# A change to a kernel

A Trainium2 kernel in Tile. Each change is traced through the code before it is run; then its result is given, and at the end why.

## The inputs

From the reference program:

~~~python
kernel_name = 'mk_adaln_d1_jaxref_r4_47b42b'
~~~

The reference program's inputs, by name, type and shape:

~~~text
L0_attn_input_: float32 [4, 512, 512]
L0_attn_in_proj_w: float32 [3136, 512]
L0_attn_conv1d_weight: float32 [2048, 1, 4]
L0_attn_conv1d_bias: float32 [2048]
L0_attn_z_bias: float32 [1024]
L0_attn_D: float32 [64]
L0_attn_out_proj_w: float32 [512, 1024]
L0_ffn_weight: float32 [512, 512]
L0_ffn_bias: float32 [512]
L0_c: float32 [4, 512]
L0_wmod: float32 [512, 3072]
~~~

## The kernel

This version passes the check below.

~~~python
from contextlib import ExitStack
from functools import partial
import numpy as np
import concourse.bass as bass
import concourse.tile as tile
from concourse import mybir
from concourse._compat import with_exitstack
from concourse.masks import make_identity
F32 = mybir.dt.float32
AF = mybir.ActivationFunctionType
ALU = mybir.AluOpType
AX = mybir.AxisListType
PSUM = bass.MemoryType.PSUM
P = 128
B, L, DM = 4, 512, 512
DI, NS, NG, NH = 1024, 64, 8, 64
HD = DI // NH
HPG = NH // NG
KS = 4
NCONV = DI + 2 * NG * NS
PROJ = NCONV + DI + NH
CH = 128
T = 256
NHALF = B * L // T
HPB = L // T
NK = DM // P
NKI = DI // P
EPS = 1e-5
SERIES = [1.0 / k for k in range(17, 1, -2)]
@with_exitstack
def adaln_mamba_block(
    ctx: ExitStack,
    tc: tile.TileContext,
    x: bass.AP,
    w_inT: bass.AP,
    conv_w: bass.AP,
    conv_b: bass.AP,
    z_b: bass.AP,
    d_skip: bass.AP,
    w_outT: bass.AP,
    ffn_w: bass.AP,
    ffn_b: bass.AP,
    cT: bass.AP,
    w_mod: bass.AP,
    out: bass.AP,
):
    nc = tc.nc
    mm = nc.tensor.matmul
    def bc(ap, n):
        return ap.unsqueeze(2).to_broadcast([ap.shape[0], ap.shape[1], n])
    def bc_mid(ap, n):
        return ap.unsqueeze(1).to_broadcast([ap.shape[0], n, ap.shape[1]])
    keep = ctx.enter_context(tc.tile_pool(name="keep", bufs=1))
    dram = ctx.enter_context(tc.tile_pool(name="dram", bufs=1, space=bass.MemoryType.DRAM))
    ps = ctx.enter_context(tc.tile_pool(name="ps", bufs=5, space=PSUM))
    wk = ctx.enter_context(tc.tile_pool(name="wk", bufs=2))
    xs_of = {}
    def load_x(h):
        tiles = []
        for j in range(2):
            xt = wk.tile([P, DM], F32, tag="xa", name=f"x_{h}_{j}", bufs=3)
            nc.sync.dma_start(xt, x[h * T + j * CH : h * T + (j + 1) * CH, :])
            tiles.append(xt)
        xs_of[h] = tiles
    load_x(0)
    ident = keep.tile([P, P], F32, name="ident")
    make_identity(nc, ident)
    ones = keep.tile([P, P], F32, name="ones")
    nc.gpsimd.memset(ones, 1.0)
    cum = keep.tile([P, 2, P], F32, name="cum")
    mid, upto = cum[:, 0, :], cum[:, 1, :]
    nc.gpsimd.affine_select(
        out=upto, in_=ones, compare_op=ALU.is_ge, fill=0.0, base=0,
        pattern=[[1, P]], channel_multiplier=-1,
    )
    after = keep.tile([P, P], F32, name="after")
    nc.gpsimd.affine_select(
        out=after, in_=ones, compare_op=ALU.is_gt, fill=0.0, base=0,
        pattern=[[-1, P]], channel_multiplier=1,
    )
    nc.vector.tensor_sub(mid, upto, upto[:, CH // 2 - 1 : CH // 2].to_broadcast([P, P]))
    mhalf = keep.tile([P, 2], F32, name="mhalf")
    nc.gpsimd.memset(mhalf, -0.5)
    NXP = 4
    xpads = []
    for i in range(NXP):
        xp = keep.tile([P, 2, 2 * HPG * 2 * HD], F32, name=f"xpad{i}")
        nc.gpsimd.memset(xp, 0.0)
        xpads.append(xp)
    NE = 4
    decays = []
    for i in range(NE):
        et = keep.tile([P, HPG, CH], F32, name=f"decay{i}")
        nc.gpsimd.memset(et[CH // 2 :, :, 0 : CH // 2], 0.0)
        decays.append(et)
    bgy = ctx.enter_context(tc.tile_pool(name="bgy", bufs=1, space=PSUM))
    gy = bgy.tile([P, 12, CH], F32, name="gy")
    cw = keep.tile([P, NCONV // P, KS], F32, name="cw")
    nc.sync.dma_start(cw, conv_w)
    cb = keep.tile([P, NCONV // P], F32, name="cb")
    nc.sync.dma_start(cb, conv_b)
    zb = keep.tile([P, NKI], F32, name="zb")
    nc.sync.dma_start(zb, z_b)
    dsk = keep.tile([P, NH], F32, name="dsk")
    nc.sync.dma_start(dsk, d_skip.partition_broadcast(P))
    nc.vector.tensor_scalar(cw, cw, 0.5, None, ALU.mult)
    nc.vector.tensor_scalar(cb, cb, 0.5, None, ALU.mult)
    nc.vector.tensor_scalar(zb, zb, 0.5, None, ALU.mult)
    win = keep.tile([P, NK, PROJ], F32, name="win")
    wout = keep.tile([P, NKI, DM], F32, name="wout")
    bwT = keep.tile([P, NK, DM], F32, name="bwT")
    modT = keep.tile([P, 4, NK, B], F32, name="modT")
    gate_d = dram.tile([B, 3, DM], F32, name="gate_d")
    sums_d = dram.tile([NHALF, 2, NH, CH], F32, name="sums_d")
    e_d = dram.tile([NHALF, NH, 2, CH], F32, name="e_d")
    r_d = dram.tile([NHALF, NH, 2, CH], F32, name="r_d")
    w_in_v = w_inT.rearrange("(k p) e -> p k e", p=P)
    def load_win(lo, hi):
        nc.sync.dma_start(win[:, :, lo:hi], w_in_v[:, :, lo:hi])
    ct = keep.tile([P, NK, B], F32, name="ct")
    nc.sync.dma_start(ct, cT)
    wm_v = w_mod.rearrange("(k p) e -> p k e", p=P)
    wms = {}
    def load_wm(t6):
        for k in range(NK):
            wms[t6, k] = wk.tile([P, DM], F32, tag="z", name=f"wm{t6}_{k}", bufs=6)
            nc.sync.dma_start(wms[t6, k], wm_v[:, k, t6 * DM : (t6 + 1) * DM])
    load_wm(1)
    load_win(NCONV + DI, PROJ)
    load_win(DI, DI + NS * NG // 2)
    load_win(DI + NS * NG, NCONV - NS * NG // 2)
    load_win(0, DI // 2)
    sc = keep.tile([P, NK, B], F32, name="sc")
    th0 = keep.tile([P, NK, B], F32, name="th0")
    nc.vector.tensor_scalar(sc, ct, 0.5, None, ALU.mult)
    nc.scalar.activation(th0, sc, AF.Tanh)
    nc.vector.scalar_tensor_tensor(sc, th0, 1.0, sc, ALU.add, ALU.mult)
    def mod_row(t6):
        pg = ps.tile([B, DM], F32, tag="mm", name=f"pg{t6}")
        for k in range(NK):
            mm(pg, sc[:, k, :], wms[t6, k], start=(k == 0), stop=(k == NK - 1))
        return pg
    def mod_cols(t6, slot):
        pg = mod_row(t6)
        row = wk.tile([B, DM], F32, tag="h2", name=f"row{t6}")
        nc.vector.tensor_scalar(row, pg, 1.0 if t6 in (1, 4) else 0.0, None, ALU.add)
        pm = ps.tile([P, NK, B], F32, tag="mm", name=f"pm{t6}")
        for dt in range(NK):
            nc.tensor.transpose(pm[:, dt, :], row[:, dt * P : (dt + 1) * P], ident[:B, :B])
        nc.vector.tensor_copy(modT[:, slot], pm)
    def gate_row(t6, res):
        pg = mod_row(t6)
        g = wk.tile([B, DM], F32, tag="t", name=f"g{t6}", bufs=1)
        sg = wk.tile([B, DM], F32, tag="h2", name=f"sg{t6}")
        ab = wk.tile([B, DM], F32, tag="h2", name=f"ab{t6}")
        nc.vector.tensor_copy(g, pg)
        nc.vector.tensor_scalar(sg, g, 0.0, 2.0, ALU.is_ge, ALU.mult)
        nc.vector.scalar_tensor_tensor(ab, g, -1.0, g, ALU.mult, ALU.max)
        nc.vector.tensor_scalar(ab, ab, 0.25, None, ALU.max)
        nc.vector.scalar_tensor_tensor(res, sg, -1.0, ab, ALU.add, ALU.mult)
    def gates_out():
        grow = wk.tile([B, 3, DM], F32, tag="gates", name="grow", bufs=1)
        brow = wk.tile([B, DM], F32, tag="th", name="brow")
        nc.sync.dma_start(brow, ffn_b.partition_broadcast(B))
        load_wm(2)
        gate_row(2, grow[:, 0, :])
        load_wm(5)
        gate_row(5, grow[:, 1, :])
        nc.vector.tensor_mul(grow[:, 2, :], grow[:, 1, :], brow)
        nc.sync.dma_start(gate_d, grow)
    def late_mod():
        load_wm(4)
        mod_cols(4, 3)
        load_wm(3)
        mod_cols(3, 2)
        nc.sync.dma_start(wout, w_outT.rearrange("(k p) e -> p k e", p=P))
    def signs(o):
        fw = wk.tile([P, DM], F32, tag="h2", name=f"fw{o}")
        nc.sync.dma_start(fw, ffn_w[o * P : (o + 1) * P, :])
        alpha = wk.tile([P, 1], F32, tag="rs1", name=f"alpha{o}")
        nc.vector.tensor_reduce(alpha, fw, AX.X, ALU.add, apply_absolute_value=True)
        nc.vector.tensor_scalar(alpha, alpha, 1.0 / DM, None, ALU.mult)
        sw = wk.tile([P, DM], F32, tag="t", name=f"sw{o}", bufs=1)
        nc.vector.tensor_scalar(sw, fw, 0.0, 2.0, ALU.is_ge, ALU.mult)
        nc.vector.tensor_scalar(sw, sw, -1.0, alpha, ALU.add, ALU.mult)
        nc.vector.tensor_sub(sw, sw, fw)
        nc.vector.tensor_add(sw, sw, fw)
        pt = ps.tile([P, NK, P], F32, tag="mm", name=f"pbw{o}")
        for i in range(NK):
            nc.tensor.transpose(pt[:, i, :], sw[:, i * P : (i + 1) * P], ident)
        nc.scalar.copy(bwT[:, :, o * P : (o + 1) * P], pt)
    mod_cols(1, 1)
    load_wm(0)
    mod_cols(0, 0)
    load_win(DI + NS * NG // 2, DI + NS * NG)
    load_win(NCONV - NS * NG // 2, NCONV)
    load_win(DI // 2, DI)
    load_win(NCONV, NCONV + DI // 2)
    load_win(NCONV + DI // 2, NCONV + DI)
    def layer_norm(tiles, name, into=None):
        n = len(tiles)
        st = wk.tile([P, n, 6], F32, tag=f"st{n}", name=f"st_{name}")
        mv = wk.tile([P, n, 2], F32, tag=f"mv{n}", name=f"mv_{name}")
        rs = wk.tile([P, n], F32, tag=f"rs{n}", name=f"rs_{name}")
        for j, t in enumerate(tiles):
            nc.vector.bn_stats(st[:, j, :], t)
            nc.vector.bn_aggr(mv[:, j, :], st[:, j, :])
        nc.vector.tensor_scalar(rs, mv[:, :, 1], EPS, None, ALU.add)
        nc.gpsimd.tensor_tensor(rs, rs, mhalf[:, :n], ALU.pow)
        for j, t in enumerate(tiles):
            nc.vector.tensor_scalar(
                into[j], t, mv[:, j, 0:1], rs[:, j : j + 1], ALU.subtract, ALU.mult
            )
    H = [dict(B={}, C={}, xt={}, xs={}, bt={}, z={}) for _ in range(NHALF)]
    def f_norm(h):
        H[h]["xn"] = xs_of.pop(h)
        layer_norm(H[h]["xn"], f"a{h}", H[h]["xn"])
    def f_hT(h):
        b = h // HPB
        hT = wk.tile([P, NK, KS - 1 + T], F32, tag="hT", name=f"hT_{h}")
        if h % HPB == 0:
            nc.gpsimd.memset(hT[:, :, 0 : KS - 1], 0.0)
        else:
            nc.gpsimd.tensor_copy(hT[:, :, 0 : KS - 1], H[h - 1]["hT"][:, :, T:])
        for d2 in range(NK // 2):
            pt = ps.tile([P, 2, T], F32, tag="mm", name=f"phT_{h}_{d2}")
            for q in range(2):
                dt = 2 * d2 + q
                for j in range(2):
                    nc.tensor.transpose(
                        pt[:, q, j * CH : (j + 1) * CH], H[h]["xn"][j][:, dt * P : (dt + 1) * P], ident
                    )
            for q in range(2):
                dt = 2 * d2 + q
                nc.scalar.activation(
                    hT[:, dt, KS - 1 :], pt[:, q, :], AF.Identity,
                    bias=modT[:, 0, dt, b : b + 1], scale=modT[:, 1, dt, b : b + 1],
                )
        H[h]["hT"] = hT
    def f_dt(h):
        hT = H[h]["hT"]
        W = 2 * NH
        def small(tag, bufs=1):
            return wk.tile([P, W], F32, tag=tag, name=f"{tag}_{h}", bufs=bufs)
        pa = ps.tile([P, W], F32, tag="mm", name=f"pa_{h}")
        for c in range(2):
            for k in range(NK):
                mm(pa[:, c * NH : (c + 1) * NH], hT[:, k, KS - 1 + c * CH : KS - 1 + (c + 1) * CH],
                   win[:, k, NCONV + DI :], start=(k == 0), stop=(k == NK - 1))
        u, r, s, q, acc, relu = (small(n) for n in ("du", "dr", "ds", "dq", "da", "dl"))
        nc.vector.tensor_scalar(relu, pa, 0.0, None, ALU.max)
        nc.scalar.activation(u, pa, AF.Abs)
        nc.scalar.activation(u, u, AF.Exp, scale=-1.0)
        nc.vector.tensor_scalar(r, u, 2.0, None, ALU.add)
        nc.vector.reciprocal(r, r)
        nc.vector.tensor_mul(s, u, r)
        nc.vector.tensor_mul(q, s, s)
        nc.vector.tensor_scalar(acc, q, SERIES[0], None, ALU.mult)
        for cf in SERIES[1:]:
            nc.vector.scalar_tensor_tensor(acc, acc, cf, q, ALU.add, ALU.mult)
        nc.vector.scalar_tensor_tensor(acc, acc, 1.0, s, ALU.add, ALU.mult)
        nc.vector.scalar_tensor_tensor(acc, acc, 2.0, relu, ALU.mult, ALU.add)
        ndt = small("ndt", 2)
        nc.vector.tensor_scalar(ndt, acc, -1.0, None, ALU.mult)
        drdt = small("drdt")
        nc.vector.reciprocal(r, acc)
        nc.vector.tensor_mul(
            drdt.rearrange("p (c h) -> p c h", c=2), r.rearrange("p (c h) -> p c h", c=2), bc_mid(dsk, 2)
        )
        H[h].update(ndt=ndt, drdt=drdt)
    def f_sums(h):
        W = 2 * NH
        ndt, drdt = H[h]["ndt"], H[h]["drdt"]
        with tc.issue_after(H[h]["last"]):
            f_sums_products(h, W, ndt, drdt)
    def f_sums_products(h, W, ndt, drdt):
        pe = ps.tile([P, 2, W], F32, tag="mm", name=f"pe_{h}")
        mm(pe[:, 0, :], after, ndt, start=True, stop=True)
        mm(pe[:, 1, :], ones, ndt, start=True, stop=True)
        ed = wk.tile([P, W], F32, tag="ed", name=f"ed_{h}")
        nc.scalar.activation(ed, pe[:, 0, :], AF.Exp)
        dec = wk.tile([P, NG, HPG], F32, tag="dec", name=f"dec_{h}")
        for r in range(2):
            part = slice(r * NS, (r + 1) * NS)
            nc.scalar.activation(
                dec[part], pe[part, 1, :].rearrange("p (j r h) -> p j r h", r=2, h=HPG)[:, :, r, :], AF.Exp
            )
        pc = ps.tile([NH, 2, 2, CH], F32, tag="mm", name=f"pc_{h}")
        for c in range(2):
            mm(pc[:, c], ndt[:, c * NH : (c + 1) * NH], cum, start=True, stop=True)
        sh = wk.tile([NH, 2, CH], F32, tag="hd", name=f"sh_{h}")
        nc.vector.tensor_copy(sh, pc[:, :, 0, :])
        nc.sync.dma_start(sums_d[h].rearrange("c h s -> h c s"), sh)
        es = wk.tile([NH, 2, CH], F32, tag="hd", name=f"es_{h}")
        nc.scalar.activation(es, pc[:, :, 1, :], AF.Exp)
        nc.sync.dma_start(e_d[h], es)
        pn = ps.tile([P, W], F32, tag="mm", name=f"pn_{h}")
        for c in range(2):
            nc.tensor.transpose(pn[:, c * NH : (c + 1) * NH], sh[:, c, :], ident[:NH, :NH])
        st = wk.tile([P, W], F32, tag="st", name=f"st_{h}")
        nc.vector.tensor_scalar(st, pn, -1.0, None, ALU.mult)
        pr = ps.tile([NH, 2, CH], F32, tag="mm", name=f"pr_{h}")
        for c in range(2):
            nc.tensor.transpose(pr[:, c, :], drdt[:, c * NH : (c + 1) * NH], ident)
        rh = wk.tile([NH, 2, CH], F32, tag="hd", name=f"rh_{h}")
        nc.vector.tensor_copy(rh, pr)
        nc.sync.dma_start(r_d[h], rh)
        H[h].update(ed=ed, dec=dec, st=st)
    def proj(pm, h, col, lo):
        for k in range(NK):
            last = mm(pm, win[:, k, col : col + P], H[h]["hT"][:, k, lo:], start=(k == 0), stop=(k == NK - 1))
        return last.ins
    def conv_pair(h, t0, name, dst=None):
        u = wk.tile([P, 2, T], F32, tag="u", name=f"u_{name}_{h}", bufs=3)
        for j in range(2):
            t = t0 + j
            pm = ps.tile([P, KS - 1 + T], F32, tag="mm", name=f"pp_{name}{j}_{h}")
            H[h]["last"] = proj(pm, h, t * P, 0)
            nc.scalar.activation(
                u[:, j, :], pm[:, KS - 1 :], AF.Identity, bias=cb[:, t : t + 1], scale=cw[:, t, KS - 1 : KS]
            )
            for k in range(KS - 1):
                nc.vector.scalar_tensor_tensor(
                    u[:, j, :], pm[:, k : k + T], cw[:, t, k : k + 1], u[:, j, :], ALU.mult, ALU.add
                )
        th = wk.tile([P, 2, T], F32, tag="th", name=f"th_{name}_{h}")
        nc.scalar.activation(th, u, AF.Tanh)
        nc.vector.scalar_tensor_tensor(u if dst is None else dst, th, 1.0, u, ALU.add, ALU.mult)
        return u
    def to_tokens(src, name):
        pt = ps.tile([P, 2, 2, P], F32, tag="mm", name=f"pt_{name}")
        for c in range(2):
            for j in range(2):
                nc.tensor.transpose(pt[:, c, j, :], src[:, j, c * CH : (c + 1) * CH], ident)
        return pt
    def f_B(h, q):
        t = wk.tile([P, 2, T], F32, tag="B", name=f"B_{h}_{q}", bufs=3)
        conv_pair(h, DI // P + 2 * q, f"B{q}", t)
        H[h]["B"][q] = t
    def f_C(h, q):
        t = wk.tile([P, 2, T], F32, tag="C", name=f"C_{h}_{q}", bufs=3)
        conv_pair(h, (DI + NG * NS) // P + 2 * q, f"C{q}", t)
        H[h]["C"][q] = t
    def f_Bt(h, q):
        pt = to_tokens(H[h]["B"][q], f"bt_{h}_{q}")
        dst = wk.tile([P, 2, 2, P], F32, tag="bt", name=f"bt_{h}_{q}", bufs=3)
        nc.scalar.copy(dst, pt)
        H[h]["bt"][q] = dst
    def f_x(h, j):
        H[h]["xc"] = conv_pair(h, 2 * j, f"x{j}")
    def f_xt(h, j):
        xc = H[h].pop("xc")
        pt = to_tokens(xc, f"xt_{h}_{j}")
        xp = xpads[(4 * h + j) % NXP]
        nc.scalar.copy(
            xp.rearrange("p c (i q e) -> p (c i) q e", q=4, e=HD)[:, :, 0:4:3, :],
            pt.rearrange("p c j (i q e) -> p (c j i) q e", q=2, e=HD),
        )
        H[h]["xt"][j] = xp
        rr = wk.tile([P, 2, T], F32, tag="rr", name=f"rr_{h}_{j}")
        for r in range(2):
            lo = (2 * j + r) * HPG
            nc.sync.dma_start(
                rr[:, r, :],
                r_d[h, lo : lo + HPG].rearrange("h c s -> h (c s)").unsqueeze(1).to_broadcast([HPG, HD, T]),
            )
        xs = wk.tile([P, 2, T], F32, tag="xs", name=f"xs_{h}_{j}", bufs=4)
        nc.gpsimd.tensor_tensor(xs, xc, rr, ALU.mult)
        H[h]["xs"][j] = xs
    def f_z(h, j):
        pm = ps.tile([P, 2, T], F32, tag="mm", name=f"pp_z{j}_{h}")
        for q in range(2):
            proj(pm[:, q, :], h, NCONV + (2 * j + q) * P, KS - 1)
        u = wk.tile([P, 2, T], F32, tag="u", name=f"uz_{h}_{j}", bufs=3)
        for q in range(2):
            nc.scalar.activation(
                u[:, q, :], pm[:, q, :], AF.Identity, bias=zb[:, 2 * j + q : 2 * j + q + 1], scale=0.5
            )
        th = wk.tile([P, 2, T], F32, tag="th", name=f"thz_{h}_{j}")
        nc.scalar.activation(th, u, AF.Tanh)
        z = wk.tile([P, 2, T], F32, tag="z", name=f"z_{h}_{j}", bufs=6)
        nc.vector.scalar_tensor_tensor(z, th, 1.0, u, ALU.add, ALU.mult)
        H[h]["z"][j] = z
    NP = NG // 2
    HPP = 2 * HPG
    states = {}
    U0, U1 = {}, {}
    n_decay = [0]
    def is_first(h, c):
        return h % HPB == 0 and c == 0
    def stage0(h, c, gp):
        n = f"{h}_{c}_{gp}"
        ets = []
        for r in range(2):
            et = decays[n_decay[0] % NE]
            n_decay[0] += 1
            lo = (2 * gp + r) * HPG
            src = sums_d[h, c, lo : lo + HPG, :]
            mid_z = CH // 2
            nc.sync.dma_start(
                et[0:mid_z].rearrange("p h s -> p (h s)"),
                src.rearrange("h s -> (h s)").partition_broadcast(mid_z),
            )
            nc.sync.dma_start(et[mid_z:, :, mid_z:], src[:, mid_z:].partition_broadcast(mid_z))
            ets.append(et)
        e = None
        if not is_first(h, c):
            e = wk.tile([P, 2, CH], F32, tag="e", name=f"e_{n}")
            for r in range(2):
                lo = (2 * gp + r) * HPG
                nc.sync.dma_start(
                    e[:, r, :],
                    e_d[h, lo : lo + HPG, c, :].unsqueeze(1).to_broadcast([HPG, HD, CH]),
                )
        U0[h, c, gp] = (ets, e)
    def glued(products):
        first = products[0]()
        with tc.issue_after(first.ins), tc.high_priority(offset=1000):
            for product in products[1:]:
                product()
    def by_rows(places, h, c, gp, stationary):
        return [
            partial(
                mm, gy[:, places[r], :], stationary[part],
                H[h]["C"][gp // 2][part, gp % 2, c * CH : (c + 1) * CH], start=True, stop=True,
            )
            for r, part in enumerate((slice(0, NS), slice(NS, P)))
        ]
    def state_out(h, c, gp):
        k = (h % HPB) * 2 + c
        return by_rows((3, 4), h, c, gp, states[h // HPB, k][:, gp, :]) if k > 0 else []
    def b_times_c(h, c, gp):
        return by_rows((8, 7), h, c, gp, H[h]["B"][gp // 2][:, gp % 2, c * CH : (c + 1) * CH])
    def stage1(h, c, gp):
        n = f"{h}_{c}_{gp}"
        ets, e = U0.pop((h, c, gp))
        gm = wk.tile([P, 2, CH], F32, tag="gm", name=f"gm_{n}", bufs=3)
        nc.vector.tensor_mul(gm, gy[:, 7:9, :], bc_mid(upto, 2))
        hd0 = c * NH + gp * HPP
        for r in range(2):
            for i in range(HPG):
                hd = hd0 + r * HPG + i
                nc.scalar.activation(
                    ets[r][:, i, :], ets[r][:, i, :], AF.Exp, bias=H[h]["st"][:, hd : hd + 1]
                )
            nc.vector.scalar_tensor_tensor(
                ets[r], ets[r], 1.0, bc_mid(gm[:, 1 - r, :], HPG), ALU.min, ALU.mult
            )
        U1[h, c, gp] = (ets, e)
    def stage2(h, c, gp):
        n = f"{h}_{c}_{gp}"
        k = (h % HPB) * 2 + c
        b = h // HPB
        ets, e = U1.pop((h, c, gp))
        hd0 = c * NH + gp * HPP
        xp = H[h]["xt"][gp][:, c, :]
        xg = xp.rearrange("p (j q e) -> p j q e", q=4, e=HD)[:, :, 0:4:3, :]
        def by_head(v):
            return v.rearrange("p (j q) -> p j q", q=2).unsqueeze(3).to_broadcast([P, HPG, 2, HD])
        py = gy[:, 0:2, :]
        for r in range(2):
            glued([
                partial(
                    mm, py[32 * j : 32 * j + 32, r, :],
                    xp[:, r * 2 * P + 32 * (2 * j + q) : r * 2 * P + 32 * (2 * j + q) + 32],
                    ets[r][:, 2 * j + q, :], start=(q == 0), stop=(q == 1),
                )
                for q in range(2) for j in range(HPG // 2)
            ])
        cs = slice(c * CH, (c + 1) * CH)
        zg = H[h]["z"][gp][:, :, cs]
        xs = H[h]["xs"][gp][:, :, cs]
        t = wk.tile([P, 2, CH], F32, tag="gm", name=f"yt_{n}", bufs=3)
        if k > 0:
            nc.vector.tensor_mul(t, gy[:, 3:5, :], e)
            nc.vector.tensor_add(t, py, t)
            nc.gpsimd.tensor_add(t, t, xs)
        else:
            nc.vector.tensor_add(t, py, xs)
        nc.gpsimd.tensor_mul(zg, t, zg)
        if k < HPB * 2 - 1:
            if gp == 0:
                states[b, k + 1] = wk.tile([P, NP, P], F32, tag="S", name=f"S_{b}_{k + 1}")
            new = states[b, k + 1][:, gp, :]
            xd = wk.tile([P, HPG, 2, HD], F32, tag="xd", name=f"xd_{n}")
            nc.gpsimd.tensor_tensor(xd, xg, by_head(H[h]["ed"][:, hd0 : hd0 + HPP]), ALU.mult)
            xd2 = xd.rearrange("p j q e -> p (j q e)")
            pst = gy[:, 9 + (c * NP + gp) % 2, :]
            bt = H[h]["bt"][gp // 2][:, c, gp % 2, :]
            for r in range(2):
                mm(pst[r * NS : (r + 1) * NS, :], bt[:, r * NS : (r + 1) * NS], xd2[:, r * P : (r + 1) * P],
                   start=True, stop=True)
            if k == 0:
                nc.vector.tensor_copy(new, pst)
            else:
                nc.gpsimd.tensor_tensor(
                    new.rearrange("p (h e) -> p h e", e=HD),
                    states[b, k][:, gp, :].rearrange("p (h e) -> p h e", e=HD),
                    bc(H[h]["dec"][:, c * NP + gp, :], HD), ALU.mult,
                )
                nc.vector.tensor_add(new, new, pst)
    gates = {}
    def load_gates(b):
        gt = wk.tile([P, 3, DM], F32, tag="gates", name=f"gates_{b}", bufs=1)
        nc.sync.dma_start(gt, gate_d[b].partition_broadcast(P))
        gates[b] = gt
    tails = {}
    def load_res(h, c):
        xr = wk.tile([P, DM], F32, tag="xa", name=f"xr_{h}_{c}", bufs=3)
        nc.sync.dma_start(xr, x[h * T + c * CH : h * T + (c + 1) * CH, :])
        tails[h, c] = xr
    def tail1(h, c):
        b = h // HPB
        x2 = tails[h, c]
        po = ps.tile([P, DM], F32, tag="mm", name=f"po_{h}_{c}")
        for g in range(NKI):
            mm(po, H[h]["z"][g // 2][:, g % 2, c * CH : (c + 1) * CH], wout[:, g, :],
               start=(g == 0), stop=(g == NKI - 1))
        t = wk.tile([P, DM], F32, tag="t", name=f"t_{h}_{c}", bufs=1)
        nc.vector.tensor_mul(t, po, gates[b][:, 0, :])
        nc.vector.tensor_add(x2, x2, t)
        layer_norm([x2], f"f{h}_{c}", [t])
        nc.gpsimd.tensor_add(x2, x2, gates[b][:, 2, :])
        tails[h, c] = (x2, t)
    def tail2(h, c):
        b = h // HPB
        x2, xn = tails[h, c]
        pt = ps.tile([P, NK, CH], F32, tag="mm", name=f"ph2_{h}_{c}")
        h2 = wk.tile([P, NK, CH], F32, tag="h2", name=f"h2_{h}_{c}")
        for dt in range(NK):
            nc.tensor.transpose(pt[:, dt, :], xn[:, dt * P : (dt + 1) * P], ident)
        for dt in range(NK):
            nc.scalar.activation(
                h2[:, dt, :], pt[:, dt, :], AF.Identity,
                bias=modT[:, 2, dt, b : b + 1], scale=modT[:, 3, dt, b : b + 1],
            )
        tails[h, c] = (x2, h2)
    def tail3(h, c):
        b = h // HPB
        x2, h2 = tails.pop((h, c))
        pf = ps.tile([P, DM], F32, tag="mm", name=f"pf_{h}_{c}")
        for k in range(NK):
            mm(pf, h2[:, k, :], bwT[:, k, :], start=(k == 0), stop=(k == NK - 1))
        o = wk.tile([P, DM], F32, tag="h2", name=f"o_{h}_{c}")
        nc.vector.tensor_mul(o, pf, gates[b][:, 1, :])
        nc.vector.tensor_add(o, o, x2)
        nc.sync.dma_start(out[h * T + c * CH : h * T + (c + 1) * CH, :], o)
    FRONT = [
        (1, load_x, ()), (2, f_norm, ()), (3, f_hT, ()), (3, f_dt, ()),
        (4, f_B, (0,)), (4, f_C, (0,)), (4, f_sums, ()), (4, f_Bt, (0,)),
        (5, f_x, (0,)), (5, f_xt, (0,)), (5, f_x, (1,)), (6, f_xt, (1,)),
        (6, f_B, (1,)), (6, f_C, (1,)), (6, f_Bt, (1,)),
        (7, f_x, (2,)), (7, f_xt, (2,)), (7, f_x, (3,)), (8, f_xt, (3,)), (8, f_z, (0,)),
    ]
    NU = 2 * NP
    steps = {}
    def at(step, f, *args):
        steps.setdefault(step, []).append((f, args))
    for h in range(NHALF):
        for step, f, args in FRONT:
            if h == 0 and f is load_x:
                continue
            at(max(-1, (h - 1) * NU + step), f, h, *args)
        for j in range(1, NP):
            at(h * NU + j - 1, f_z, h, j)
        if h % HPB == 0:
            at(h * NU + 3, load_gates, h // HPB)
        for c in range(2):
            end = h * NU + (c + 1) * NP
            at(end - 1, load_res, h, c)
            at(end, tail1, h, c)
            at(end + 1, tail2, h, c)
            at(end + 2, tail3, h, c)
    at(-1, gates_out)
    at(-1, late_mod)
    for o in range(NK):
        at(o // 2, signs, o)
    units = [(h, c, gp) for h in range(NHALF) for c in range(2) for gp in range(NP)]
    for step in range(-1, max(steps) + 1):
        for f, args in steps.get(step, []):
            f(*args)
        new = units[step + 2 : step + 3] if step >= 0 else units[0:2]
        if step < 0:
            for unit in new:
                glued(b_times_c(*unit))
                stage0(*unit)
                stage1(*unit)
        elif step < len(units):
            products = state_out(*units[step])
            for unit in new:
                products += b_times_c(*unit)
            if products:
                glued(products)
            stage2(*units[step])
            for unit in new:
                stage0(*unit)
                stage1(*unit)
_OUT = ((B, L, DM), np.float32)
def kernel(
    L0_attn_input_, L0_attn_in_proj_w, L0_attn_conv1d_weight, L0_attn_conv1d_bias, L0_attn_z_bias,
    L0_attn_D, L0_attn_out_proj_w, L0_ffn_weight, L0_ffn_bias, L0_c, L0_wmod,
):
    import concourse.bacc as bacc
    from concourse.bass_utils import run_bass_kernel_spmd
    def cols(v):
        v = np.asarray(v)
        v = v.reshape(v.shape[0] // P, P, *v.shape[1:])
        return np.ascontiguousarray(v.swapaxes(0, 1))
    ins = {
        "x": np.ascontiguousarray(np.asarray(L0_attn_input_).reshape(B * L, DM)),
        "w_inT": np.ascontiguousarray(np.asarray(L0_attn_in_proj_w).T),
        "conv_w": cols(np.asarray(L0_attn_conv1d_weight).reshape(NCONV, KS)),
        "conv_b": cols(L0_attn_conv1d_bias),
        "z_b": cols(L0_attn_z_bias),
        "d_skip": np.ascontiguousarray(L0_attn_D),
        "w_outT": np.ascontiguousarray(np.asarray(L0_attn_out_proj_w).T),
        "ffn_w": np.ascontiguousarray(L0_ffn_weight),
        "ffn_b": np.ascontiguousarray(L0_ffn_bias),
        "cT": cols(np.asarray(L0_c).T),
        "w_mod": np.ascontiguousarray(L0_wmod),
    }
    nc = bacc.Bacc("TRN2", target_bir_lowering=False, num_devices=1)
    aps = [
        nc.dram_tensor(f"in_{k}", v.shape, mybir.dt.from_np(v.dtype), kind="ExternalInput").ap()
        for k, v in ins.items()
    ]
    shape, dtype = _OUT
    res = nc.dram_tensor("res", (B * L, DM), mybir.dt.from_np(np.dtype(dtype)), kind="ExternalOutput").ap()
    with tile.TileContext(nc) as tc:
        adaln_mamba_block(tc, *aps, res)
    r = run_bass_kernel_spmd(nc, [{f"in_{k}": v for k, v in ins.items()}], core_ids=[0])
    return r.results[0]["res"].reshape(shape)
~~~

## The check

Each version is built for the chip and then run in the instruction-level simulator with its race detector on. The run must end, and the outputs must be finite and agree with the reference within bounds. A version can fail by a data race, a semaphore race, a deadlock, NaN or inf, wrong values, a read of memory that it has not written, or a refusal by the build. The simulator fills memory that was never written with NaN and refuses most reads of bytes that still belong to an earlier tile. Tile gives a tile its slot at its first write; tiles of one tag take their slots in the order in which the code first writes them, while other ready work may be reordered; a deadlock over slots is found when the kernel is built.

## Change 1, to the kernel above

~~~diff
--- before.py
+++ after.py
@@ -52,7 +52,7 @@
         return ap.unsqueeze(1).to_broadcast([ap.shape[0], n, ap.shape[1]])
     keep = ctx.enter_context(tc.tile_pool(name="keep", bufs=1))
     dram = ctx.enter_context(tc.tile_pool(name="dram", bufs=1, space=bass.MemoryType.DRAM))
-    ps = ctx.enter_context(tc.tile_pool(name="ps", bufs=5, space=PSUM))
+    ps = ctx.enter_context(tc.tile_pool(name="ps", bufs=6, space=PSUM))
     wk = ctx.enter_context(tc.tile_pool(name="wk", bufs=2))
     xs_of = {}
     def load_x(h):
@@ -93,8 +93,6 @@
         et = keep.tile([P, HPG, CH], F32, name=f"decay{i}")
         nc.gpsimd.memset(et[CH // 2 :, :, 0 : CH // 2], 0.0)
         decays.append(et)
-    bgy = ctx.enter_context(tc.tile_pool(name="bgy", bufs=1, space=PSUM))
-    gy = bgy.tile([P, 12, CH], F32, name="gy")
     cw = keep.tile([P, NCONV // P, KS], F32, name="cw")
     nc.sync.dma_start(cw, conv_w)
     cb = keep.tile([P, NCONV // P], F32, name="cb")
@@ -247,33 +245,29 @@
             for k in range(NK):
                 mm(pa[:, c * NH : (c + 1) * NH], hT[:, k, KS - 1 + c * CH : KS - 1 + (c + 1) * CH],
                    win[:, k, NCONV + DI :], start=(k == 0), stop=(k == NK - 1))
-        u, r, s, q, acc, relu = (small(n) for n in ("du", "dr", "ds", "dq", "da", "dl"))
+        u, r, q, acc, relu = (small(n) for n in ("du", "dr", "dq", "da", "dl"))
         nc.vector.tensor_scalar(relu, pa, 0.0, None, ALU.max)
         nc.scalar.activation(u, pa, AF.Abs)
         nc.scalar.activation(u, u, AF.Exp, scale=-1.0)
         nc.vector.tensor_scalar(r, u, 2.0, None, ALU.add)
         nc.vector.reciprocal(r, r)
-        nc.vector.tensor_mul(s, u, r)
-        nc.vector.tensor_mul(q, s, s)
+        nc.vector.tensor_mul(u, u, r)
+        nc.vector.tensor_mul(q, u, u)
         nc.vector.tensor_scalar(acc, q, SERIES[0], None, ALU.mult)
         for cf in SERIES[1:]:
             nc.vector.scalar_tensor_tensor(acc, acc, cf, q, ALU.add, ALU.mult)
-        nc.vector.scalar_tensor_tensor(acc, acc, 1.0, s, ALU.add, ALU.mult)
+        nc.vector.scalar_tensor_tensor(acc, acc, 1.0, u, ALU.add, ALU.mult)
         nc.vector.scalar_tensor_tensor(acc, acc, 2.0, relu, ALU.mult, ALU.add)
-        ndt = small("ndt", 2)
+        ndt = small("ndt")
         nc.vector.tensor_scalar(ndt, acc, -1.0, None, ALU.mult)
-        drdt = small("drdt")
+        drdt = r
         nc.vector.reciprocal(r, acc)
-        nc.vector.tensor_mul(
-            drdt.rearrange("p (c h) -> p c h", c=2), r.rearrange("p (c h) -> p c h", c=2), bc_mid(dsk, 2)
-        )
+        by_chunk = r.rearrange("p (c h) -> p c h", c=2)
+        nc.vector.tensor_mul(by_chunk, by_chunk, bc_mid(dsk, 2))
         H[h].update(ndt=ndt, drdt=drdt)
     def f_sums(h):
         W = 2 * NH
-        ndt, drdt = H[h]["ndt"], H[h]["drdt"]
-        with tc.issue_after(H[h]["last"]):
-            f_sums_products(h, W, ndt, drdt)
-    def f_sums_products(h, W, ndt, drdt):
+        ndt = H[h]["ndt"]
         pe = ps.tile([P, 2, W], F32, tag="mm", name=f"pe_{h}")
         mm(pe[:, 0, :], after, ndt, start=True, stop=True)
         mm(pe[:, 1, :], ones, ndt, start=True, stop=True)
@@ -294,6 +288,10 @@
         es = wk.tile([NH, 2, CH], F32, tag="hd", name=f"es_{h}")
         nc.scalar.activation(es, pc[:, :, 1, :], AF.Exp)
         nc.sync.dma_start(e_d[h], es)
+        H[h].update(ed=ed, dec=dec, sh=sh)
+    def f_turned_sums(h):
+        W = 2 * NH
+        sh, drdt = H[h]["sh"], H[h]["drdt"]
         pn = ps.tile([P, W], F32, tag="mm", name=f"pn_{h}")
         for c in range(2):
             nc.tensor.transpose(pn[:, c * NH : (c + 1) * NH], sh[:, c, :], ident[:NH, :NH])
@@ -305,13 +303,13 @@
         rh = wk.tile([NH, 2, CH], F32, tag="hd", name=f"rh_{h}")
         nc.vector.tensor_copy(rh, pr)
         nc.sync.dma_start(r_d[h], rh)
-        H[h].update(ed=ed, dec=dec, st=st)
+        H[h].update(st=st)
     def proj(pm, h, col, lo):
         for k in range(NK):
             last = mm(pm, win[:, k, col : col + P], H[h]["hT"][:, k, lo:], start=(k == 0), stop=(k == NK - 1))
         return last.ins
     def conv_pair(h, t0, name, dst=None):
-        u = wk.tile([P, 2, T], F32, tag="u", name=f"u_{name}_{h}", bufs=3)
+        u = wk.tile([P, 2, T], F32, tag="u", name=f"u_{name}_{h}", bufs=4)
         for j in range(2):
             t = t0 + j
             pm = ps.tile([P, KS - 1 + T], F32, tag="mm", name=f"pp_{name}{j}_{h}")
@@ -347,9 +345,9 @@
         nc.scalar.copy(dst, pt)
         H[h]["bt"][q] = dst
     def f_x(h, j):
-        H[h]["xc"] = conv_pair(h, 2 * j, f"x{j}")
+        H[h]["xc", j] = conv_pair(h, 2 * j, f"x{j}")
     def f_xt(h, j):
-        xc = H[h].pop("xc")
+        xc = H[h].pop(("xc", j))
         pt = to_tokens(xc, f"xt_{h}_{j}")
         xp = xpads[(4 * h + j) % NXP]
         nc.scalar.copy(
@@ -370,8 +368,8 @@
     def f_z(h, j):
         pm = ps.tile([P, 2, T], F32, tag="mm", name=f"pp_z{j}_{h}")
         for q in range(2):
-            proj(pm[:, q, :], h, NCONV + (2 * j + q) * P, KS - 1)
-        u = wk.tile([P, 2, T], F32, tag="u", name=f"uz_{h}_{j}", bufs=3)
+            H[h]["last"] = proj(pm[:, q, :], h, NCONV + (2 * j + q) * P, KS - 1)
+        u = wk.tile([P, 2, T], F32, tag="u", name=f"uz_{h}_{j}", bufs=4)
         for q in range(2):
             nc.scalar.activation(
                 u[:, q, :], pm[:, q, :], AF.Identity, bias=zb[:, 2 * j + q : 2 * j + q + 1], scale=0.5
@@ -384,7 +382,7 @@
     NP = NG // 2
     HPP = 2 * HPG
     states = {}
-    U0, U1 = {}, {}
+    U0, U1, G = {}, {}, {}
     n_decay = [0]
     def is_first(h, c):
         return h % HPB == 0 and c == 0
@@ -418,24 +416,33 @@
         with tc.issue_after(first.ins), tc.high_priority(offset=1000):
             for product in products[1:]:
                 product()
-    def by_rows(places, h, c, gp, stationary):
+    def by_rows(gy, slot, h, c, gp, stationary):
         return [
             partial(
-                mm, gy[:, places[r], :], stationary[part],
+                mm, gy[:, r, slot, :], stationary[part],
                 H[h]["C"][gp // 2][part, gp % 2, c * CH : (c + 1) * CH], start=True, stop=True,
             )
             for r, part in enumerate((slice(0, NS), slice(NS, P)))
         ]
-    def state_out(h, c, gp):
-        k = (h % HPB) * 2 + c
-        return by_rows((3, 4), h, c, gp, states[h // HPB, k][:, gp, :]) if k > 0 else []
-    def b_times_c(h, c, gp):
-        return by_rows((8, 7), h, c, gp, H[h]["B"][gp // 2][:, gp % 2, c * CH : (c + 1) * CH])
+    def burst(old, new):
+        gy = ps.tile([P, 2, 4, CH], F32, tag="gy", bufs=1, name="gy_" + "_".join(map(str, old or new)))
+        products = []
+        if old is not None:
+            h, c, gp = old
+            k = (h % HPB) * 2 + c
+            if k > 0:
+                products += by_rows(gy, 1, h, c, gp, states[h // HPB, k][:, gp, :])
+                G[old, 1] = gy
+        if new is not None:
+            h, c, gp = new
+            products += by_rows(gy, 0, h, c, gp, H[h]["B"][gp // 2][:, gp % 2, c * CH : (c + 1) * CH])
+            G[new, 0] = gy
+        glued(products)
     def stage1(h, c, gp):
         n = f"{h}_{c}_{gp}"
         ets, e = U0.pop((h, c, gp))
         gm = wk.tile([P, 2, CH], F32, tag="gm", name=f"gm_{n}", bufs=3)
-        nc.vector.tensor_mul(gm, gy[:, 7:9, :], bc_mid(upto, 2))
+        nc.vector.tensor_mul(gm, G.pop(((h, c, gp), 0))[:, :, 0, :], bc_mid(upto, 2))
         hd0 = c * NH + gp * HPP
         for r in range(2):
             for i in range(HPG):
@@ -444,7 +451,7 @@
                     ets[r][:, i, :], ets[r][:, i, :], AF.Exp, bias=H[h]["st"][:, hd : hd + 1]
                 )
             nc.vector.scalar_tensor_tensor(
-                ets[r], ets[r], 1.0, bc_mid(gm[:, 1 - r, :], HPG), ALU.min, ALU.mult
+                ets[r], ets[r], 1.0, bc_mid(gm[:, r, :], HPG), ALU.min, ALU.mult
             )
         U1[h, c, gp] = (ets, e)
     def stage2(h, c, gp):
@@ -457,7 +464,7 @@
         xg = xp.rearrange("p (j q e) -> p j q e", q=4, e=HD)[:, :, 0:4:3, :]
         def by_head(v):
             return v.rearrange("p (j q) -> p j q", q=2).unsqueeze(3).to_broadcast([P, HPG, 2, HD])
-        py = gy[:, 0:2, :]
+        py = ps.tile([P, 2, CH], F32, tag="mm", name=f"py_{n}")
         for r in range(2):
             glued([
                 partial(
@@ -472,7 +479,7 @@
         xs = H[h]["xs"][gp][:, :, cs]
         t = wk.tile([P, 2, CH], F32, tag="gm", name=f"yt_{n}", bufs=3)
         if k > 0:
-            nc.vector.tensor_mul(t, gy[:, 3:5, :], e)
+            nc.vector.tensor_mul(t, G.pop(((h, c, gp), 1))[:, :, 1, :], e)
             nc.vector.tensor_add(t, py, t)
             nc.gpsimd.tensor_add(t, t, xs)
         else:
@@ -485,7 +492,7 @@
             xd = wk.tile([P, HPG, 2, HD], F32, tag="xd", name=f"xd_{n}")
             nc.gpsimd.tensor_tensor(xd, xg, by_head(H[h]["ed"][:, hd0 : hd0 + HPP]), ALU.mult)
             xd2 = xd.rearrange("p j q e -> p (j q e)")
-            pst = gy[:, 9 + (c * NP + gp) % 2, :]
+            pst = ps.tile([P, P], F32, tag="mm", name=f"pst_{n}")
             bt = H[h]["bt"][gp // 2][:, c, gp % 2, :]
             for r in range(2):
                 mm(pst[r * NS : (r + 1) * NS, :], bt[:, r * NS : (r + 1) * NS], xd2[:, r * P : (r + 1) * P],
@@ -545,12 +552,16 @@
         nc.vector.tensor_mul(o, pf, gates[b][:, 1, :])
         nc.vector.tensor_add(o, o, x2)
         nc.sync.dma_start(out[h * T + c * CH : h * T + (c + 1) * CH, :], o)
+    def behind(h, f, *args):
+        with tc.issue_after(H[h]["last"]):
+            f(h, *args)
     FRONT = [
         (1, load_x, ()), (2, f_norm, ()), (3, f_hT, ()), (3, f_dt, ()),
-        (4, f_B, (0,)), (4, f_C, (0,)), (4, f_sums, ()), (4, f_Bt, (0,)),
-        (5, f_x, (0,)), (5, f_xt, (0,)), (5, f_x, (1,)), (6, f_xt, (1,)),
-        (6, f_B, (1,)), (6, f_C, (1,)), (6, f_Bt, (1,)),
-        (7, f_x, (2,)), (7, f_xt, (2,)), (7, f_x, (3,)), (8, f_xt, (3,)), (8, f_z, (0,)),
+        (4, f_B, (0,)), (4, f_C, (0,)), (5, f_x, (0,)), (5, behind, (f_sums,)), (5, behind, (f_Bt, 0)),
+        (5, f_x, (1,)), (5, behind, (f_turned_sums,)), (5, behind, (f_xt, 0)),
+        (6, f_B, (1,)), (6, f_C, (1,)), (6, behind, (f_xt, 1)),
+        (7, f_x, (2,)), (7, behind, (f_Bt, 1)), (7, f_x, (3,)), (7, behind, (f_xt, 2)),
+        (8, f_z, (0,)), (8, behind, (f_xt, 3)),
     ]
     NU = 2 * NP
     steps = {}
@@ -582,15 +593,12 @@
         new = units[step + 2 : step + 3] if step >= 0 else units[0:2]
         if step < 0:
             for unit in new:
-                glued(b_times_c(*unit))
+                burst(None, unit)
                 stage0(*unit)
                 stage1(*unit)
         elif step < len(units):
-            products = state_out(*units[step])
-            for unit in new:
-                products += b_times_c(*unit)
-            if products:
-                glued(products)
+            if new or not is_first(*units[step][:2]):
+                burst(units[step], new[0] if new else None)
             stage2(*units[step])
             for unit in new:
                 stage0(*unit)
~~~

### Trace

1. The diff in order.
 - Pool `ps` goes from `bufs=5` to `bufs=6`. Pool `bgy` and its three-bank `gy` go away.
 - `f_dt`: tag `ds` is dropped, `u` is reused as the ratio, `ndt` goes from two slots to one, and `drdt` becomes `r`.
 - `f_sums` is split. `f_turned_sums` takes the `pn`, `st`, `pr`, `rh` part, and `sh` is kept in `H`.
 - Tag `u` goes from 3 to 4 slots, `xc` is keyed by `j`, and `f_z` sets `last`.
 - `burst` allocates `gy` as `[P, 2, 4, CH]` under tag `gy`, one slot; dict `G` carries it. `gm` is indexed by `r`.
 - `py` and `pst` become tiles of tag `mm`.
 - `behind` wraps pieces of `FRONT`, and `FRONT` is reordered.

2. PSUM space. Each `mm` tile is at most 2 KiB (`pc` is 2*2*128*4 = 2048 bytes), so six slots take 6 banks. `gy` is 2*4*128*4 = 4096 bytes, 2 banks. The sum is 8 of 8.

3. SBUF space. Growth is one `u` slot, 2048 bytes, less `ds`, one `ndt` and `drdt`, 1536 bytes: net +512. The total looks close, so it is added in bytes per partition, small tiles rounded up to 32.
 - `keep`: ident, ones, after 1536; cum 1024; mhalf 32; xpads 16384; decays 16384; cw, cb, zb, dsk 608; win 50176; wout 16384; bwT 8192; modT, ct, sc, th0 448. Sum 111168.
 - `wk`: xa 6144, z 12288, h2 4096, t 2048, gates 6144, th 4096, norm statistics 448, hT 8320, du/dr/dq/da/dl 2560, ndt 512, ed 1024, dec 512, st 1024, hd 2048, u 8192, B 6144, C 6144, bt 6144, rr 4096, xs 8192, e 2048, gm 3072, S 4096, xd 2048. Sum 101440.
 - Total 212608 against about 212,800 (about 208 KiB). It fits by about 200 bytes. Builder constants are not printed, so a small doubt stays.

4. `f_dt` values. `tensor_mul(u, u, r)` leaves u/(u+2), `tensor_mul(q, u, u)` its square, and the closing product multiplies by `u`, formerly `s`. `r` is then overwritten by `reciprocal(r, acc)` after its last use as 1/(u+2), and multiplied in place by `dsk`. All are same-index elementwise updates. The arithmetic is unchanged.

5. Does the one-slot `ndt` or `r` get overwritten early? `f_dt(h+1)` sits at step 8h+3. The readers of `ndt(h)` and `r(h)` are `f_sums(h)` and `f_turned_sums(h)` at step 8(h-1)+5. Every reader precedes the next writer in the code, so Tile can release the slot.

6. Tag `hd`, two slots: `sh`, `es`, `rh`. `rh` takes the slot of `es` or of `sh`, whichever is free: the last reader of `es` is its DMA, those of `sh` are its DMA and the `pn` transposes, all written before `tensor_copy(rh, pr)`. No cycle.

7. Tag `u`, four slots, at step -1: B0, C0, x0, x1, B1, C1, x2, x3. x2 is the seventh; by then B0, C0 are finished, and x0 was read by `behind(f_xt, 0)` earlier in the list. x3 follows `f_xt 1`. `uz_0_0` comes before `f_xt 3` with only x3 alive, x2 having been turned at step -1. Peak live count in code order stays under four.

8. Is anything read before the new order writes it? For h, the first `stage1` is unit 8h at step 8(h-1)+6. `st`, `sums_d` and `e_d` come at 8(h-1)+5; `B 0` and `C 0` at +4. `r_d` is written by `f_turned_sums`, listed before `f_xt 0`. Unit (h,0,2) is new at step 8h; `B 1`, `C 1` came at 8(h-1)+6. `bt 1` comes at +7 and is read at 8h+2. For h=0, all but `f_z` and `f_xt 3` fall at step -1, and unit (0,0,3) reaches `stage2` only at step 3.

9. The shared `xpads[j]`: `f_xt(h, j)` runs at 8(h-1)+5+j, and the last read of the earlier contents is unit (h-1,1,j) at 8(h-1)+4+j. Each write follows its last read by one step, and the tile's tracking orders the pair.

10. `gy` with one slot: could burst s wait on something after it? Burst s-1 wrote slot 1 for unit s-1, read by `stage2` in step s-1, and slot 0 for unit s+1, read by `stage1` in step s-1. Both precede burst s. At step -1 each of the two bursts has its `stage1` before the next burst. At the last steps `new` is empty and `burst(units[step], None)` holds state products only, with k=3, so `products[0]` exists. At step 0, k=0, only the new unit's products go in, and `stage2` takes the `else` branch without touching `G`.

11. Banks of `gy`. The two products of `by_rows` contract partitions 0–63 and 64–127, so they are different row tiles. The Trainium skill's PSUM page says two matmuls from different row tiles must not write one bank at once. Index r has stride 4*128*4 = 2048 bytes, so r=0 owns the first bank and r=1 the second, for both slots. Row tiles never share a bank. A later `start=True` in the same bank clears bits only, and each product is a single matmul, so its data survives.

12. Indices. Formerly `(8, 7)` reversed r, hence `gm[:, 1 - r, :]`; now `gm[:, r, :]` reads `gy[:, r, 0, :]`. State products in slot 1 keep order r = 0, 1, matching `e[:, r, :]`.

13. `py`: eight matmuls per r with K=128, outputs in 32-partition quadrants. Per quadrant j, r=0 runs q=0 with start and q=1, then r=1 does the same. A `start` for r=1 before q=1 of r=0 would break the sum; the language states that two same-bank TensorE writes of one tile keep queue order, which closes it. `pst` is filled on partitions 0–63 and 64–127 before `tensor_copy` or `tensor_add` reads it. Vector instructions here take one PSUM input each, and the GpSimd ones none.

14. `issue_after` edges: `f_sums` hangs on x0's last matmul, `f_xt 3` on `f_z`'s. Each target is traced before its followers, so edges point backward. Other tags checked: `C(h+1,1)` at 8h+6 needs `C(h,0)`, last read at 8h+5; `bt(h+1,1)` at 8h+7 needs `bt(h,0)`, last read by 8h+5. Slot waits also point backward, so no cycle forms.

15. One builder matter: `burst(None, (0,0,0))` and `burst((0,0,0), ...)` both name a tile `gy_0_0_0`. Whether repeated names are accepted is not in the printed lines; nothing shown makes names a key.

16. Weighing: no fault found. The riskiest new access is the recycled two-bank `gy`, closed by the r-major shape `[P, 2, 4, CH]` and by both readers standing before the next `burst`. Remaining doubt lies in about 200 bytes of SBUF slack and the repeated name. The forecast is a pass.

Verdict before the run: it passes the check (chance of passing: 82 in 100).

### Result

The version passed the check.

## Why change 1 passed

A near version produced NaN or inf:

~~~text
NonfiniteError: r_d_118 has 32768 nan elements, 100%
~~~

From that version to this one (the hunks that bear on the fault; 6 others are left out):

~~~diff
--- before.py
+++ after.py
@@ -560,5 +559,5 @@
         (1, load_x, ()), (2, f_norm, ()), (3, f_hT, ()), (3, f_dt, ()),
         (4, f_B, (0,)), (4, f_C, (0,)), (5, f_x, (0,)), (5, behind, (f_sums,)), (5, behind, (f_Bt, 0)),
-        (5, f_x, (1,)), (5, behind, (f_xt, 0)), (5, behind, (f_turned_sums,)),
+        (5, f_x, (1,)), (5, behind, (f_turned_sums,)), (5, behind, (f_xt, 0)),
         (6, f_B, (1,)), (6, f_C, (1,)), (6, behind, (f_xt, 1)),
         (7, f_x, (2,)), (7, behind, (f_Bt, 1)), (7, f_x, (3,)), (7, behind, (f_xt, 2)),
~~~

The most breakable place is the split of `f_sums`. `r_d` is now written in `f_turned_sums`, by `nc.sync.dma_start(r_d[h], rh)`, and read in `f_xt` through `r_d[h, lo : lo + HPG]`. Tile derives read-after-write dependencies from the accesses in the order the code traces them, so the writer must be traced first. In `FRONT` the entry `(5, behind, (f_turned_sums,))` stands before `(5, behind, (f_xt, 0))`; that order keeps it right.

The near version has the two entries the other way round. There the `f_xt(h, 0)` load of `rr` precedes any write of `r_d[h]`, and each h has its own slice, so no earlier pass could have filled it. The message names `r_d_118` with 32768 NaN elements, 100%. One load covers HPG × HD × T = 8 × 16 × 256 = 32768 elements, exactly one r of `f_xt`. The simulator's NaN fill of unwritten memory shows up there.

In the kernel before the change, `f_sums` did all of this at `(4, f_sums, ())`, ahead of every `f_xt`. The rule comes from the code's order and the message. On a chip the load would take whatever bytes DRAM held (not run).

The trace in hindsight. Step 8 decided it: "`r_d` is written by `f_turned_sums`, listed before `f_xt 0`" is the order that the near version lacks. The recounts agree: 111168 + 101440 = 212608 bytes, about 200 under a limit of about 212,800, and eight PSUM banks. The result settles the two doubts left open, the SBUF slack of step 3, which rested on unprinted builder constants, and the repeated name `gy_0_0_0` of step 15: the build accepted both. Step 16 called the `gy` tile the riskiest access; the near run points to `r_d` instead.

To carry over. When a helper that writes a DRAM scratch tile is split and its pieces are reordered in a schedule list, check for each scratch tile that the writing piece is listed before the first piece that loads from it.
